# A change to a kernel

A Trainium2 kernel in raw Bass. Each change is traced through the code before it is run; then its result is given, and at the end why.

## The inputs

From the reference program:

~~~python
kernel_name = 'mk_conv_seq_d2_conv_nchw512_r4_beae93'
~~~

The reference program's inputs, by name, type and shape:

~~~text
x: float32 [16, 128, 32, 32]
L0_conv_norm_w: float32 [128]
L0_conv_norm_b: float32 [128]
L0_conv_qkv_w: float32 [384, 128]
L0_conv_qkv_b: float32 [384]
L0_conv_proj_w: float32 [128, 128]
L0_conv_proj_b: float32 [128]
L1_conv_norm1_w: float32 [1, 128, 1, 1]
L1_conv_conv_w: float32 [128, 128]
L1_conv_conv_b: float32 [128]
L1_conv_norm2_w: float32 [1, 128, 1, 1]
L1_conv_ffn_w1: float32 [512, 128]
L1_conv_ffn_b1: float32 [512]
L1_conv_ffn_w2: float32 [128, 512]
L1_conv_ffn_b2: float32 [128]
~~~

## The kernel

This version passes the check below. Parts that the changes do not touch are left out, as marked.

~~~python
import concourse.bass as bass
from concourse import mybir
from contextlib import ExitStack
IMAGES, C, PIXELS = 16, 128, 1024
HEADS, GROUPS, HIDDEN = 8, 32, 512
CH = C // HEADS
HALF = 512
NT = PIXELS // HALF
NK = PIXELS // 128
UNIT_HEADS = 4
UNITS = IMAGES * HEADS // UNIT_HEADS
STEPS = NT * NK
# ... lines 13 to 29 stand in the diff
    if isinstance(value, int) and value <= 0:
        return
    eng.wait_ge(sem, value)
def settled(eng, sem, value):
    eng.wait_ge(sem, value)
def held(eng, value):
    if not is_number(value):
        eng.compute_val(value)
    return value
def is_number(v):
    return isinstance(v, int)
def score_head(k):
    return 2 * (k // 2) + 1 - k % 2
def images_until(b):
    return min(b + 1, IMAGES) if is_number(b) else b + 1
def is_first(b):
    return is_number(b) and b == 0
def has_image(b):
    return not is_number(b) or 0 <= b < IMAGES
def has_unit(u):
    return not is_number(u) or 0 <= u < UNITS
# ... lines 51 to 56 left out
def build(nc, d):
    fp32, fp32r = mybir.dt.float32, mybir.dt.float32r
    ALU, ACT, AX = mybir.AluOpType, mybir.ActivationFunctionType, mybir.AxisListType
    with ExitStack() as ctx:
        def sb(name, shape, dt=fp32):
            return ctx.enter_context(nc.sbuf_tensor(name, shape, dt))
# ... lines 63 to 69 stand in the diff
        hid = sb("hid", [128, PIXELS])
        q_full, k_full = sb("q_full", [128, PIXELS]), sb("k_full", [128, PIXELS])
        q_high, q_low = sb("q_high", [128, PIXELS], fp32r), sb("q_low", [128, PIXELS], fp32r)
        k_high, k_low = sb("k_high", [128, PIXELS], fp32r), sb("k_low", [128, PIXELS], fp32r)
        raw = sb("raw", [128, PIXELS])
        attn = sb("attn", [128, PIXELS])
        inv_den = sb("inv_den", [128, PIXELS])
        den = sb("den", [128, PIXELS // CH])
        inv = sb("inv", [128, PIXELS // CH])
# ... lines 79 to 89 stand in the diff
        g_mean, g_dev, g_square, g_mix, g_var, g_rstd, g_scale, g_tmp, g_shift, gn_eps, neg_half, settle = (
            gn[:, i:i + 1] for i in range(12))
        wconv = sb("wconv", [128, C])
        wconv_high, wconv_low = sb("wconv_high", [128, C], fp32r), sb("wconv_low", [128, C], fp32r)
# ... lines 94 to 100 stand in the diff
        def act2(t, m):
            return probs[:, HB * t + m, :]
        averager = sb("averager", [128, 32])
        rms_in, rms_out, mean_eps, eps, neg_halves = (sb(name, [128, 16]) for name in (
            "rms_in", "rms_out", "mean_eps", "eps", "neg_halves"))
        psum = ctx.enter_context(nc.psum_tensor("psum", [128, 8, HALF], fp32))
# ... lines 107 to 113 stand in the diff
            return psum[:, n, :] if fills(b) else misc
        weights_in, x_in = sem("weights_in"), [sem(f"x_in{n}") for n in range(4)]
        x_rest_in = sem("x_rest_in")
        setup_done, stacks_set = sem("setup_done"), sem("stacks_set")
        stack_in, rows_in = sem("stack_in"), sem("rows_in")
        heads_in, inv_out, inv_in = sem("heads_in"), sem("inv_out"), sem("inv_in")
# ... lines 120 to 135 stand in the diff
        ffn_weights_in, ffn_setup = sem("ffn_weights_in"), sem("ffn_setup")
        squares1, squares2, sums_ready, sums_taken = (
            sem("squares1"), sem("squares2"), sem("sums_ready"), sem("sums_taken"))
        rms_in_done, mean_ready, rms_ready, rms_stored, inv1_in, inv2_in = (
            sem("rms_in_done"), sem("mean_ready"), sem("rms_ready"), sem("rms_stored"), sem("inv1_in"), sem("inv2_in"))
        weights_rounded, weights_split = sem("weights_rounded"), sem("weights_split")
        normed1_ready, normed2_ready = sem("normed1_ready"), sem("normed2_ready")
        act1_rounded, act1_split, normed2_rounded, normed2_split = (
            sem("act1_rounded"), sem("act1_split"), sem("normed2_rounded"), sem("normed2_split"))
        conv_ready, conv_taken, hidden_ready, act2_ready, ffn_ready, result_ready, result_out = (
            sem("conv_ready"), sem("conv_taken"), sem("hidden_ready"), sem("act2_ready"), sem("ffn_ready"),
            sem("result_ready"), sem("result_out"))
        def run(eng, slot, refine, activate=lambda c: None):
            def image(b, parity):
                for half in range(2):
                    slot(b, parity, half)
            for b in range(-2, 2):
                image(b, b % 2)
            for i in range(1, IMAGES // 2 - 1):
                for parity in range(2):
# ... lines 156 to 164 stand in the diff
            activate(-3)
            slot(IMAGES, 0, 0, 1)
            refine(-2)
            slot(IMAGES, 0, 0, 2)
            refine(-1)
            slot(IMAGES, 0, 0, 3)
            refine(0)
            for c in range(1, IMAGES - FIRST):
# ... lines 173 to 184 stand in the diff
        @block.sync
# ... lines 186 to 212 stand in the diff
                    rows = slice(CH * h, CH * h + CH)
                    sp.dma_start(attn[rows, :], raw[32 * g:32 * g + CH, :]).then_inc(heads_in, 16)
                    sp.dma_start(den[rows, :], raw[32 * g + CH:32 * g + CH + 1, :].rearrange(
# ... lines 216 to 264 stand in the diff
                else:
                    sp.wait_ge(attn_ready, IMAGES)
                    sp.dma_start(w12, d["w12"]).then_inc(ffn_weights_in, 16)
            def refine(c):
                if is_number(c) and c in (-FIRST, -1):
                    load_ffn_weights(c)
                made, stored = held(sp, c + (FIRST + 1)), held(sp, c * 16 + 16 * (FIRST + 1))
                used2, used1 = held(sp, c + CONV), held(sp, c + FIRST)
                if norms(c):
                    sp.wait_ge(sums_taken, made)
# ... lines 275 to 277 left out
                    sp.wait_ge(rms_ready, made)
                    sp.dma_start(d["rms"].rearrange("a (k f) -> (a k) f", f=16), rms_out[:, :]).then_inc(rms_stored, 16)
                    sp.wait_ge(rms_stored, stored)
                    if has_image(c + FIRST):
                        at_least(sp, normed1_ready, used1)
                        sp.dma_start(inv_rms1, d["rms"][1:2, :].broadcast_to([128, PIXELS])).then_inc(inv1_in, 16)
                    if has_image(c + CONV):
                        at_least(sp, normed2_ready, used2)
# ... lines 286 to 292 stand in the diff
            sp.wait_ge(stacks_set, 2)
# ... lines 294 to 304 stand in the diff
                nc.gpsimd.tensor_tensor(out=g_dev, in0=mean_var[:, 0:1], in1=g_mean,
                                        op=ALU.subtract).then_inc(gn_step, 1)
                pool.wait_ge(gn_step, step + 1)
                nc.gpsimd.tensor_tensor(out=g_square, in0=g_dev, in1=g_dev, op=ALU.mult).then_inc(gn_step, 1)
                pool.wait_ge(gn_step, step + 2)
                nc.gpsimd.tensor_tensor(out=g_mix, in0=g_square, in1=mean_var[:, 1:2], op=ALU.add).then_inc(gn_mix, 1)
            def scale_and_shift(b):
                step = (b + 2) * 5
                pool.wait_ge(gn_var, b + 3)
                nc.gpsimd.tensor_tensor(out=g_rstd, in0=g_var, in1=neg_half, op=ALU.pow).then_inc(gn_step, 1)
                pool.wait_ge(gn_step, step + 3)
# ... lines 316 to 318 left out
                pool.wait_ge(gn_step, step + 4)
                nc.gpsimd.tensor_tensor(out=g_tmp, in0=g_mean, in1=g_scale, op=ALU.mult).then_inc(gn_step, 1)
                pool.wait_ge(gn_step, step + 5)
                nc.gpsimd.tensor_tensor(out=g_shift, in0=params[:, NORM_B:NORM_B + 1], in1=g_tmp,
                                        op=ALU.subtract).then_inc(gn_scaled, 1)
                pool.wait_ge(gn_scaled, b + 3)
# ... lines 325 to 342 stand in the diff
                        nc.gpsimd.tensor_tensor(out=attn[:, :], in0=attn[:, :], in1=inv_den[:, :],
                                                op=ALU.mult).then_inc(attn_ready, 1)
                    if has_image(b - 1) and part in (None, 3):
                        for t in range(NT):
                            pool.wait_ge(proj_taken, (b - 1) * NT + (t + 1))
                            half_image = image_of_x(b - 1, HALF * t, HALF)
                            nc.gpsimd.tensor_tensor(out=half_image, in0=attn[:, HALF * t:HALF * t + HALF],
# ... lines 350 to 360 stand in the diff
                    at_least(pool, rms_stored, c * 16 + 16 * FIRST)
                    nc.gpsimd.tensor_tensor(out=mean_eps[:, :], in0=rms_in[:, :], in1=eps[:, :],
                                            op=ALU.add).then_inc(mean_ready, 1)
# ... lines 364 to 370 stand in the diff
            nc.gpsimd.memset(eps[:, :], RMS_EPS).then_inc(ffn_setup, 1)
            run(pool, slot, refine)
        @block.tensor
        def _(pe):
            def values_of(c, part):
                if part == 0:
                    pe.wait_ge(hid_ready, c + 1)
                for k in range(4):
                    chunk = 4 * part + k
                    last = nc.tensor.matmul(misc[:, 128 * k:128 * k + 128], hid[:, 128 * chunk:128 * chunk + 128],
                                            wv[:, :], start=True, stop=True)
                last.then_inc(v_ready, 1)
# ... lines 383 to 401 stand in the diff
                        nc.tensor.matmul(misc[:, 0:1], group_mean[:, :], mean_var[:, 0:1],
                                         start=True, stop=True).then_inc(gn_mean, 1)
                    if s == 4 and has_image(b + 1):
# ... lines 405 to 407 left out
                    if s == 6 and has_image(b + 1):
                        pe.wait_ge(v_full, b * 2 + 3)
                        values_of(b + 1, 1)
                    if s == 9 and has_image(c):
                        at_least(pe, v_full, b * 2 + 4)
                        pe.wait_ge(gn_mix, b + 3)
                        nc.tensor.matmul(misc[:, 0:1], group_mean[:, :], g_mix, start=True, stop=True).then_inc(gn_group, 1)
# ... lines 415 to 421 stand in the diff
                            pe.wait_ge(proj_taken, b * 2 - 1)
                        nc.tensor.matmul(misc, wp[:, :], attn[:, HALF * t:HALF * t + HALF],
# ... lines 424 to 434 stand in the diff
                    weight, t = ((wq, 0), (wq, 1), (wk, 0), (wk, 1))[n]
                    nc.tensor.matmul(qk_bank(b, n), weight[:, :], hid[:, HALF * t:HALF * t + HALF],
# ... lines 437 to 463 stand in the diff
                if lo == 0:
                    pe.wait_ge(probs_ready, u * TILES + (4 * s + 4))
                    if chunk == 0:
                        at_least(pe, acc_taken, u * NT + s // NK)
                    if s == 0 and half == 0:
                        pe.wait_ge(v_full, u + 2)
                for k in range(UNIT_HEADS):
                    g = score_head(k)
                    last = nc.tensor.matmul(acc[32 * g:32 * g + 32, lo:hi],
# ... lines 473 to 476 left out
                if hi == HALF:
                    last.then_inc(pv_done, 1)
            def weigh_before(u, parity, half, s, lo, hi):
                if s == 0:
                    if has_unit(u - 1):
                        if half == 0:
                            weigh_values(u - 1, 1 - parity, 1, STEPS - 1, lo, hi)
                        else:
                            weigh_values(u - 1, parity, 0, STEPS - 1, lo, hi)
                elif has_unit(u):
                    weigh_values(u, parity, half, s - 1, lo, hi)
            def slot(b, parity, half, part=None):
                u = b * 2 + half
                for s in steps_of(part):
# ... lines 491 to 497 stand in the diff
                            side_jobs(b, parity, half, s)
                        if k == middle and not broken:
                            weigh_before(u, parity, half, s, 0, QUARTER)
                    weigh_before(u, parity, half, s, 0 if broken else QUARTER, HALF)
            def product(out, weights, high, low):
# ... lines 503 to 506 left out
            def convolve(c, t):
# ... lines 508 to 511 left out
                product(psum[:, CONV_BANKS[t], :], (wconv_high[:, :], wconv_low[:, :]),
                        act1_high[:, half], act1_low[:, half]).then_inc(conv_ready, 1)
# ... lines 514 to 522 left out
            def down(c, t):
                at_least(pe, result_ready, c * NT + t)
                for m in range(HB):
                    pe.wait_ge(act2_ready, c * (NT * HB) + (t * HB + m + 1))
                    at = HIDDEN + 128 * m
# ... lines 528 to 567 left out
            pe.wait_ge(weights_in, 16 * WEIGHT_DMAS)
            pe.wait_ge(setup_done, 3)
            nc.tensor.matmul(misc[:, 0:1], wp[:, :], params[:, V_B:V_B + 1], start=True, stop=True).then_inc(bias_ready, 1)
# ... lines 571 to 573 left out
        def _(act):
            def clear_acc(u, s):
                if s % NK == 1 and has_unit(u if s > 1 else u - 1):
                    t = 0 if s > 1 else 1
                    v = u if s > 1 else u - 1
                    act.wait_ge(pv_done, v * STEPS + NK * (t + 1))
                    at_least(act, heads_in, v * (16 * HEAD_DMAS))
# ... lines 581 to 592 stand in the diff
                    nc.scalar.copy(g_mean, misc[:, 0:1]).then_inc(mean_taken, 1)
                if half == 0 and s == 9 and k == 3 and has_image(b + 2):
                    act.wait_ge(gn_group, b + 3)
                    nc.scalar.activation(g_var, misc[:, 0:1], ACT.Identity, bias=gn_eps).then_inc(gn_var, 1)
                if half == 0 and s in (4, 6) and k == 3 and has_image(b + 1):
                    part = (s - 4) // 2
                    act.wait_ge(v_ready, b * 2 + 3 + part)
                    at_least(act, pv_done, u * STEPS)
                    nc.scalar.copy(values[:, 1 - parity, 4 * part:4 * part + 4, :, 0:CH],
                                   misc.rearrange("p (k h i) -> p k h i", k=4, i=CH)).then_inc(v_full, 1)
                if half == 0 and s in (13, 15) and k == 3 and has_image(b - 1):
                    t = (s - 13) // 2
                    act.wait_ge(proj_ready, (b - 1) * NT + (t + 1))
                    nc.scalar.activation(attn[:, HALF * t:HALF * t + HALF], misc, ACT.Identity,
                                         bias=out_bias[:, :]).then_inc(proj_taken, 1)
                if half == 1 and s in QK_STEPS and k == 3 and has_image(b + 2):
                    n = QK_STEPS.index(s)
# ... lines 610 to 622 stand in the diff
                    clear_acc(u, s)
                    for k in range(UNIT_HEADS):
                        if has_unit(u):
                            tile = u * TILES + 4 * s + k
                            act.wait_ge(scores_ready, tile + 1)
                            if k == 0:
                                at_least(act, pv_done, u * STEPS + (s - 1))
                            nc.scalar.activation(probs[:, tile % 8, :], psum[:, tile % BANKS, :],
                                                 ACT.Exp, scale=SCALE).then_inc(probs_ready, 1)
                        side_jobs(b, parity, half, s, k)
            def gelu_hidden(c, t):
                for m in range(HB):
                    act.wait_ge(hidden_ready, c * (NT * HB) + (t * HB + m + 1))
                    if m == 0:
                        at_least(act, ffn_ready, c * NT + (t - 1))
                    nc.scalar.activation(act2(t, m), psum[:, HIDDEN_BANKS[m], :], ACT.Gelu,
                                         bias=params[:, FFN_B1 + m:FFN_B1 + m + 1]).then_inc(act2_ready, 1)
# ... lines 640 to 649 left out
            def refine(c):
# ... lines 651 to 657 left out
                if has_image(c + CONV):
                    act.wait_ge(conv_taken, (c + CONV) * NT + NT)
                    at_least(act, sums_ready, c + FIRST)
                    nc.scalar.activation(square2, image_of_x(c + CONV), ACT.Square).then_inc(squares2, 1)
# ... lines 662 to 667 left out
                if has_image(c + CONV - 1):
                    act.wait_ge(normed2_ready, c + CONV)
                    at_least(act, hidden_ready, (c + CONV - 1) * (NT * HB))
                    nc.scalar.copy(normed2_high, normed2).then_inc(normed2_rounded, 1)
            act.wait_ge(weights_in, 16 * WEIGHT_DMAS)
            act.wait_ge(setup_done, 3)
            run(act, slot, refine, activate)
            store(IMAGES - 1)
# ... lines 676 to 725 stand in the diff
                nc.vector.tensor_copy(high, full).then_inc(weights_rounded, 1)
                dve.wait_ge(weights_rounded, n)
                nc.vector.tensor_tensor(out=low, in0=full, in1=high.bitcast(fp32),
                                        op=ALU.subtract).then_inc(weights_split, 1)
            def convolved(c, t):
                dve.wait_ge(conv_ready, c * NT + (t + 1))
# ... lines 732 to 734 left out
            def activate(c):
                dve.wait_ge(act1_rounded, c + FIRST)
                nc.vector.tensor_tensor(out=act1_low, in0=act1, in1=act1_high.bitcast(fp32),
                                        op=ALU.subtract).then_inc(act1_split, 1)
# ... lines 739 to 800 left out
def kernel(x, L0_conv_norm_w, L0_conv_norm_b, L0_conv_qkv_w, L0_conv_qkv_b, L0_conv_proj_w, L0_conv_proj_b,
# ... lines 802 to 816 left out
    for at, v in ((NORM_W, L0_conv_norm_w), (NORM_B, L0_conv_norm_b), (Q_B, split_b[0]), (K_B, split_b[1]), (V_B, value_b),
                  (PROJ_B, L0_conv_proj_b), (RMS1_W, L1_conv_norm1_w), (CONV_B, L1_conv_conv_b),
                  (RMS2_W, L1_conv_norm2_w), (FFN_B2, L1_conv_ffn_b2)):
        columns[at] = flat(v)
    for m in range(HB):
        columns[FFN_B1 + m] = flat(L1_conv_ffn_b1)[128 * m:128 * m + 128]
    arrays = {
        "x": np.asarray(x).reshape(IMAGES, C, PIXELS),
        "params": np.stack(columns, axis=1),
# ... lines 826 to 832 stand in the diff
    }
    arrays = {k: np.ascontiguousarray(v) for k, v in arrays.items()}
    nc = bacc.Bacc("TRN2", target_bir_lowering=False, num_devices=1)
    fp32 = mybir.dt.float32
    d = {k: nc.dram_tensor(f"in_{k}", v.shape, fp32, kind="ExternalInput").ap() for k, v in arrays.items()}
    d["out"] = nc.dram_tensor("out", (IMAGES, C, PIXELS), fp32, kind="ExternalOutput").ap()
# ... lines 839 to 843 left out
~~~

## The check

Each version is built for the chip and then run in the instruction-level simulator with its race detector on. The run must end, and the outputs must be finite and agree with the reference within bounds. A version can fail by a data race, a semaphore race, a deadlock, NaN or inf, wrong values, a read of memory that it has not written, or a refusal by the build. The simulator fills memory that was never written with NaN and refuses most reads of bytes that still belong to an earlier tile. The race detector takes semaphore waits and drains, with what follows from them, as order. Queue order serves between TensorE's matmuls and transposes, except in the row-tile case below; on another engine it does not order a compute instruction's write after an earlier compute instruction's read, whatever the distance. It also counts as data races, when nothing orders them, two engines on one PSUM bank and 32-partition quadrant, reads included; two matmuls from different row tiles of one tiling mode into one bank and quadrant; and two Pool instructions in which different Q7 cores both read or both write the same 16 partitions, the cores being counted from each operand's start partition. A wait on an engine's compute instruction covers its earlier compute instructions. Most reads of SBUF or PSUM bytes last written under another tensor's name are refused, padding included.

## Change 1, to the kernel above

~~~diff
--- before.py
+++ after.py
@@ -13,17 +13,17 @@
 RING = 4
 ROWS = 64
 MAX_ROW = ROWS - 2
-LEAD = 6
+LEAD = 13
 BANKS = 3
 TILES = 4 * STEPS
 GN_EPS, RMS_EPS = 1e-5, 1e-8
-STACK_DMAS, ROW_DMAS, HEAD_DMAS, WEIGHT_DMAS = 12, 8, 8, 7
+STACK_DMAS, ROW_DMAS, HEAD_DMAS, WEIGHT_DMAS = 18, 2, 8, 6
 SCALE = 1.0 / CH ** 0.5
 HB = HIDDEN // 128
 CONV, FIRST = 2, 4
 QUARTER = 256
-QK_STEPS = (3, 6, 10, 14)
-SIDE_STEPS = ((3, 4, 6, 9, 11, 13, 15), (3, 6, 10, 11, 14))
+QK_STEPS = (3, 6, 10, 13)
+SIDE_STEPS = ((3, 4, 6, 9, 13, 15), QK_STEPS)
 (NORM_W, NORM_B, Q_B, K_B, PROJ_B, RMS1_W, CONV_B, RMS2_W, FFN_B2, V_B, FFN_B1) = range(11)
 PARAMS = FFN_B1 + HB
 def at_least(eng, sem, value):
@@ -63,7 +63,7 @@
         def sem(name):
             return ctx.enter_context(nc.semaphore(name))
         x, params = sb("x_sb", [128, IMAGES, PIXELS]), sb("params_sb", [128, PARAMS])
-        q_stack = sb("q_stack", [128, RING, 2, PIXELS], fp32r)
+        q_stack = sb("q_stack", [128, RING, NT, 2, HALF], fp32r)
         k_stack = sb("k_stack", [128, RING, 2, PIXELS], fp32r)
         probs = sb("probs", [128, 8, HALF])
         values = sb("values", [128, 2, NK, HEADS, 32])
@@ -79,11 +79,11 @@
         wq, wk, wv = sb("wq", [128, C]), sb("wk", [128, C]), sb("wv", [128, C])
         wp = sb("wp", [128, C])
         out_bias = sb("out_bias", [128, 1])
-        group_mean, identity = sb("group_mean", [128, C]), sb("identity", [128, C])
-        maxes = sb("maxes", [128, 32, 2])
-        neg_max = sb("neg_max", [128, 32])
-        row_full = sb("row_full", [32, 128])
-        row_high, row_low = sb("row_high", [32, 128], fp32r), sb("row_low", [32, 128], fp32r)
+        group_mean = sb("group_mean", [128, C])
+        maxes = sb("maxes", [128, NT, 2, 8, 2])
+        neg_max = sb("neg_max", [128, 2, 8])
+        parts = sb("parts", [128, 2, 2, 8], fp32r)
+        rows = sb("rows", [32, 128], fp32r)
         stats = sb("stats", [128, 2, 6])
         mean_var = sb("mean_var", [128, 2])
         gn = sb("gn", [128, 12])
@@ -94,7 +94,8 @@
         w1_high, w1_low = q_high[:, 0:HIDDEN], q_low[:, 0:HIDDEN]
         square1, square2, normed2 = k_full[:, :], hid[:, :], q_full[:, :]
         normed1, act1 = k_high[:, :].bitcast(fp32), k_low[:, :].bitcast(fp32)
-        act1_high, act1_low, normed2_high, normed2_low = (q_stack[:, place, i, :] for place in range(2) for i in range(2))
+        act1_high, act1_low, normed2_high, normed2_low = (
+            q_stack[:, place, i, :, :].rearrange("p a f -> p (a f)") for place in range(2) for i in range(2))
         old_values = values[:, 0, :, :, :].rearrange("p k h i -> p (k h i)")
         inv_rms1, sums = old_values[:, 0:PIXELS], old_values[:, PIXELS:PIXELS + HALF]
         inv_rms2, w12, result = raw[:, :], inv_den[:, :], attn[:, :]
@@ -107,7 +108,7 @@
         acc, misc = psum[:, 6, :], psum[:, 7, :]
         HIDDEN_BANKS, CONV_BANKS, SUMS_BANK, OUT_BANK = (0, 1, 2, 7), (3, 4), 5, 6
         def steps_of(part):
-            return {None: range(STEPS), 0: range(2), 1: range(2, 6), 2: range(6, 10), 3: range(10, STEPS)}[part]
+            return {None: range(STEPS), 0: range(2), 1: range(2, 7), 2: range(7, 13), 3: range(13, STEPS)}[part]
         def fills(b):
             return is_number(b) and b == -2
         def qk_bank(b, n):
@@ -120,16 +121,16 @@
         stats_ready, gn_stats, gn_mean, gn_mix, gn_group, gn_var = (
             sem("stats_ready"), sem("gn_stats"), sem("gn_mean"), sem("gn_mix"), sem("gn_group"), sem("gn_var"))
         gn_scaled = sem("gn_scaled")
-        hid_ready, qk_ready, qk_full, split_done = (
-            sem("hid_ready"), sem("qk_ready"), sem("qk_full"), sem("split_done"))
+        hid_ready, qk_ready, qk_full, qk_high, split_done = (
+            sem("hid_ready"), sem("qk_ready"), sem("qk_full"), sem("qk_high"), sem("split_done"))
         v_ready, v_full = sem("v_ready"), sem("v_full")
-        max_ready, max_taken, neg_max_ready, max_turned, rows_ready = (
-            sem("max_ready"), sem("max_taken"), sem("neg_max_ready"), sem("max_turned"), sem("rows_ready"))
+        max_ready, max_taken, neg_max_ready, high_ready, parts_ready, rows_ready = (
+            sem("max_ready"), sem("max_taken"), sem("neg_max_ready"), sem("high_ready"), sem("parts_ready"),
+            sem("rows_ready"))
         scores_ready, probs_ready, pv_done, acc_taken = (
             sem("scores_ready"), sem("probs_ready"), sem("pv_done"), sem("acc_taken"))
         inv_ready, attn_ready, proj_ready, proj_taken = (
             sem("inv_ready"), sem("attn_ready"), sem("proj_ready"), sem("proj_taken"))
-        row_high_ready = sem("row_high_ready")
         bias_ready, bias_taken = sem("bias_ready"), sem("bias_taken")
         mean_taken = sem("mean_taken")
         gn_step, added = sem("gn_step"), sem("added")
@@ -156,9 +157,10 @@
                     image(i * 2 + parity, parity)
             image(IMAGES - 2, 0)
             slot(IMAGES - 1, 1, 0)
+            for part in range(2):
+                slot(IMAGES - 1, 1, 1, part)
             refine(-4)
-            for part in range(3):
-                slot(IMAGES - 1, 1, 1, part)
+            slot(IMAGES - 1, 1, 1, 2)
             refine(-3)
             slot(IMAGES - 1, 1, 1, 3)
             slot(IMAGES, 0, 0, 0)
@@ -173,12 +175,10 @@
                 refine(c)
             for c in range(IMAGES - FIRST, IMAGES):
                 refine(c)
-        def max_item(u, parity, half, s):
-            if s + LEAD < STEPS:
-                return u + 1, (2 * parity + half + 1) % RING, s + LEAD
-            return u + 2, (2 * parity + half + 2) % RING, s + LEAD - STEPS
+        def max_item(u, s):
+            return divmod(u * STEPS + s + LEAD, STEPS)
         def max_tile(u, s, k):
-            return u * TILES + TILES + 4 * (LEAD + s) + k
+            return 4 * (u * STEPS + s + LEAD) + k
         def image_of_x(b, lo=0, n=PIXELS):
             return x[:, one(b), lo:lo + n].squeeze(1)
         block = ctx.enter_context(nc.Block())
@@ -186,27 +186,30 @@
         def _(sp):
             def load_x(b, signal):
                 sp.dma_start(x[:, b, :], d["x"][b]).then_inc(signal, 16)
-            def stack(q_rounded, rounded, split, parity, half):
+            def stack(c, half):
                 for ready, count, pieces in (
-                        (qk_full, q_rounded, ((q_stack, 0, q_high), (q_stack, 1, q_high))),
-                        (qk_full, rounded, ((k_stack, 0, k_high), (k_stack, 2, k_high))),
-                        (split_done, split, ((q_stack, 2, q_low), (k_stack, 1, k_low)))):
+                        (qk_high, 2 * c + 1, ((q_stack, 0, q_high), (q_stack, 1, q_high))),
+                        (qk_high, 2 * c + 2, ((k_stack, 0, k_high), (k_stack, 2, k_high))),
+                        (split_done, 2 * c + 2, ((q_stack, 2, q_low), (k_stack, 1, k_low)))):
                     sp.wait_ge(ready, count)
                     for dst, n, part in pieces:
                         for j in range(2):
-                            rows = slice(64 * half + 32 * j, 64 * half + 32 * j + 32)
+                            lines = slice(64 * half + 32 * j, 64 * half + 32 * j + 32)
                             at = ROWS * j + CH * n
-                            sp.dma_start(dst[at:at + CH, 2 * parity + half, :, :].bitcast(fp32),
-                                         part[rows, :].bitcast(fp32)).then_inc(stack_in, 16)
-            def maximum_rows(parity, half):
-                for p in range(2):
-                    for j in range(2):
-                        head = 2 * p + j
-                        for n, src in enumerate((row_high, row_low)):
-                            at = ROWS * j + MAX_ROW + n
-                            row = q_stack[at:at + 1, 2 * parity + half, p, :].bitcast(fp32)
-                            sp.dma_start(row.rearrange("o (k f) -> o k f", f=128),
-                                         src[NK * head:NK * head + NK, :].bitcast(fp32)).then_inc(rows_in, 16)
+                            if dst is k_stack:
+                                sp.dma_start(k_stack[at:at + CH, (2 * c + half) % RING, :, :].bitcast(fp32),
+                                             part[lines, :].bitcast(fp32)).then_inc(stack_in, 16)
+                                continue
+                            for t in range(NT):
+                                sp.dma_start(q_stack[at:at + CH, (2 * c + half) % RING, t, :, :].bitcast(fp32),
+                                             part[lines, HALF * t:HALF * t + HALF].bitcast(fp32)).then_inc(stack_in, 16)
+            def maximum_rows(v, t):
+                sp.wait_ge(rows_ready, NT * v + t + 1)
+                for j in range(2):
+                    at = ROWS * j + MAX_ROW
+                    row = q_stack[at:at + 2, v % RING, t, :, :].bitcast(fp32).rearrange("n p f -> n (p f)")
+                    sp.dma_start(row.rearrange("n (k f) -> n k f", f=128),
+                                 rows[16 * j:16 * j + 16, :].bitcast(fp32)).then_inc(rows_in, 16)
             def heads(half):
                 for g in range(UNIT_HEADS):
                     h = UNIT_HEADS * half + g
@@ -216,49 +219,34 @@
                         "o (k f) -> o k f", k=CH)).then_inc(heads_in, 16)
             def slot(b, parity, half, part=None):
                 u = b * 2 + half
-                scored = held(sp, u * TILES)
-                taken, placed = held(sp, u * NT), held(sp, (u - 1) * (16 * HEAD_DMAS))
-                turned, rowed = held(sp, u + 2), held(sp, (u + 1) * (16 * ROW_DMAS))
-                if half == 0:
-                    q_rounded, rounded, split = held(sp, b * 4 + 6), held(sp, b * 4 + 8), held(sp, b * 2 + 4)
-                    stacked = held(sp, (b + 1) * (2 * 16 * STACK_DMAS) + 16 * STACK_DMAS)
-                    inverted, written, projected = held(sp, b), held(sp, b * 16), held(sp, (b - 1) * NT)
-                else:
-                    q_rounded, rounded, split = held(sp, b * 4 + 10), held(sp, b * 4 + 12), held(sp, b * 2 + 6)
-                    stacked = held(sp, (b + 2) * (2 * 16 * STACK_DMAS))
-                    inverted, projected = held(sp, b), held(sp, b * NT)
-                if part in (2, 3):
-                    return
                 if has_unit(u - 1) and part in (None, 0):
-                    at_least(sp, acc_taken, taken)
+                    at_least(sp, acc_taken, u * NT)
                     if half == 1:
-                        at_least(sp, added, projected)
-                        at_least(sp, inv_ready, inverted)
-                    at_least(sp, heads_in, placed)
+                        at_least(sp, added, b * NT)
+                        at_least(sp, inv_ready, b)
+                    at_least(sp, heads_in, (u - 1) * (16 * HEAD_DMAS))
                     heads(1 - half)
-                if half == 0 and has_image(b + 1):
-                    at_least(sp, scores_ready, scored)
-                    at_least(sp, stack_in, stacked)
-                    stack(q_rounded, rounded, split, 1 - parity, 1)
                 if is_first(b) and half == 0:
                     for n in range(4, IMAGES):
                         load_x(n, x_rest_in)
+                if has_unit(u) and part in (None, 1):
+                    maximum_rows(u, 1)
                 if half == 0 and has_image(b - 1) and part in (None, 1):
-                    sp.wait_ge(inv_ready, inverted)
-                    at_least(sp, proj_ready, projected)
+                    sp.wait_ge(inv_ready, b)
+                    at_least(sp, proj_ready, (b - 1) * NT)
                     sp.dma_start(d["inv"].rearrange("h (k f) -> (h k) f", k=CH), inv[:, :]).then_inc(inv_out, 16)
-                    sp.wait_ge(inv_out, written)
+                    sp.wait_ge(inv_out, b * 16)
                     for h in range(HEADS):
                         sp.dma_start(inv_den[CH * h:CH * h + CH, :],
                                      d["inv"][h:h + 1, :].broadcast_to([CH, PIXELS])).then_inc(inv_in, 16)
+                if half == 0 and has_image(b + 1):
+                    at_least(sp, scores_ready, u * TILES)
+                    stack(b + 1, 1)
                 if has_unit(u + 1):
-                    sp.wait_ge(rows_ready, turned)
-                    at_least(sp, rows_in, rowed)
-                    maximum_rows(parity if half == 0 else 1 - parity, 1 - half)
+                    maximum_rows(u + 1, 0)
                 if half == 1 and has_image(b + 2):
-                    at_least(sp, scores_ready, scored)
-                    at_least(sp, stack_in, stacked)
-                    stack(q_rounded, rounded, split, parity, 0)
+                    at_least(sp, scores_ready, u * TILES)
+                    stack(b + 2, 0)
             def load_ffn_weights(c):
                 if c == -FIRST:
                     sp.dma_start(wconv[:, :], d["wconv"]).then_inc(ffn_weights_in, 16)
@@ -286,7 +274,7 @@
                         sp.dma_start(inv_rms2, d["rms"][0:1, :].broadcast_to([128, PIXELS])).then_inc(inv2_in, 16)
             load_x(0, x_in[0])
             for tile, name in ((wq, "wq"), (wk, "wk"), (wv, "wv"), (wp, "wp"), (group_mean, "group_mean"),
-                               (identity, "identity"), (params, "params")):
+                               (params, "params")):
                 sp.dma_start(tile[:, :], d[name]).then_inc(weights_in, 16)
             for n in range(1, 4):
                 load_x(n, x_in[n])
@@ -294,11 +282,14 @@
             run(sp, slot, refine)
         @block.gpsimd
         def _(pool):
-            def maximum_parts(turned):
-                pool.wait_ge(row_high_ready, turned)
-                at_least(pool, rows_in, (turned - 1) * (16 * ROW_DMAS))
-                nc.gpsimd.tensor_tensor(out=row_low[:, :], in0=row_full[:, :], in1=row_high[:, :].bitcast(fp32),
-                                        op=ALU.subtract).then_inc(rows_ready, 1)
+            def maximum_parts(v, t):
+                n = NT * v + t
+                pool.wait_ge(neg_max_ready, n + 1)
+                at_least(pool, rows_ready, n)
+                nc.gpsimd.tensor_copy(parts[:, :, 0, :], neg_max[:, :, :]).then_inc(high_ready, 1)
+                pool.wait_ge(high_ready, n + 1)
+                nc.gpsimd.tensor_tensor(out=parts[:, :, 1, :], in0=neg_max[:, :, :], in1=parts[:, :, 0, :].bitcast(fp32),
+                                        op=ALU.subtract).then_inc(parts_ready, 1)
             def group_statistics(b):
                 step = (b + 2) * 5
                 pool.wait_ge(mean_taken, b + 3)
@@ -325,18 +316,23 @@
                 at_least(pool, v_ready, (b + 2) * 2)
                 nc.gpsimd.tensor_scalar(hid[:, :], image_of_x(b + 2), g_scale, g_shift,
                                         op0=ALU.mult, op1=ALU.add).then_inc(hid_ready, 1)
-            def low_part(full, high, low, made):
-                pool.wait_ge(qk_full, made)
+            def split(full, high, low, c, n):
+                pool.wait_ge(qk_full, 4 * c + 2 * n + 2)
+                at_least(pool, stack_in, c * (2 * 16 * STACK_DMAS))
+                nc.gpsimd.tensor_copy(high[:, :], full[:, :]).then_inc(qk_high, 1)
+                pool.wait_ge(qk_high, 2 * c + n + 1)
                 nc.gpsimd.tensor_tensor(out=low[:, :], in0=full[:, :], in1=high[:, :].bitcast(fp32),
                                         op=ALU.subtract).then_inc(split_done, 1)
             def slot(b, parity, half, part=None):
                 u = b * 2 + half
+                if has_unit(u) and part in (None, 1):
+                    maximum_parts(u, 1)
                 if half == 0:
                     if has_image(b + 2):
                         group_statistics(b)
                         scale_and_shift(b)
                     if has_unit(u + 1):
-                        maximum_parts(u + 2)
+                        maximum_parts(u + 1, 0)
                     if has_image(b - 1) and part in (None, 2):
                         pool.wait_ge(inv_in, b * (16 * HEADS))
                         pool.wait_ge(heads_in, b * (2 * 16 * HEAD_DMAS))
@@ -350,11 +346,11 @@
                                                     in1=half_image, op=ALU.add).then_inc(added, 1)
                 if half == 1:
                     if has_image(b + 2):
-                        low_part(q_full, q_high, q_low, (b + 2) * 4 + 2)
+                        split(q_full, q_high, q_low, b + 2, 0)
                     if has_unit(u + 1):
-                        maximum_parts(u + 2)
+                        maximum_parts(u + 1, 0)
                     if has_image(b + 2):
-                        low_part(k_full, k_high, k_low, (b + 2) * 4 + 4)
+                        split(k_full, k_high, k_low, b + 2, 1)
             def refine(c):
                 if norms(c):
                     pool.wait_ge(rms_in_done, c * 64 + 64 * (FIRST + 1))
@@ -364,7 +360,7 @@
                     pool.wait_ge(mean_ready, c + (FIRST + 1))
                     nc.gpsimd.tensor_tensor(out=rms_out[:, :], in0=mean_eps[:, :], in1=neg_halves[:, :],
                                             op=ALU.pow).then_inc(rms_ready, 1)
-            nc.gpsimd.memset(q_stack[:, :, :, :].bitcast(fp32), 0.0).then_inc(stacks_set, 1)
+            nc.gpsimd.memset(q_stack[:, :, :, :, :].bitcast(fp32), 0.0).then_inc(stacks_set, 1)
             pool.wait_ge(weights_in, 16 * WEIGHT_DMAS)
             pool.wait_ge(setup_done, 3)
             nc.gpsimd.memset(neg_halves[:, :], -0.5).then_inc(ffn_setup, 1)
@@ -383,19 +379,8 @@
             def side_jobs(b, parity, half, s):
                 u = b * 2 + half
                 c = b + 2
-                if s == 11 and has_unit(u + 1):
-                    pe.wait_ge(neg_max_ready, u + 2)
-                    at_least(pe, row_high_ready, u + 1)
-                    if half == 0:
-                        at_least(pe, v_full, images_until(b + 1) * 2)
-                        at_least(pe, gn_var, images_until(b + 2))
-                    else:
-                        at_least(pe, qk_full, b * 4 + 11 if has_image(b + 2) else images_until(b + 2) * 4)
-                    at_least(pe, proj_taken, images_until(b - 2 + half) * NT)
-                    nc.tensor.transpose(misc[0:32, 0:128], neg_max[:, :], identity[:, :]).then_inc(max_turned, 1)
                 if half == 0:
                     if s == 3 and (has_image(c) or has_image(b + 1)):
-                        at_least(pe, row_high_ready, u + 1)
                         at_least(pe, qk_full, images_until(b + 1) * 4)
                     if s == 3 and has_image(c):
                         pe.wait_ge(gn_stats, b + 3)
@@ -415,7 +400,8 @@
                     if s in (13, 15) and has_image(b - 1):
                         t = (s - 13) // 2
                         if t == 0:
-                            at_least(pe, row_high_ready, min(u + 2, UNITS) if is_number(u) else u + 2)
+                            at_least(pe, gn_var, images_until(b + 2))
+                            at_least(pe, v_full, images_until(b + 1) * 2)
                             at_least(pe, proj_taken, (b - 1) * 2)
                             pe.wait_ge(attn_ready, b)
                         else:
@@ -424,11 +410,10 @@
                                          start=True, stop=True).then_inc(proj_ready, 1)
                 elif s in QK_STEPS and has_image(c):
                     n = QK_STEPS.index(s)
-                    if n == 3:
-                        at_least(pe, row_high_ready, min(u + 2, UNITS))
                     if n == 0:
                         pe.wait_ge(hid_ready, b + 3)
-                        at_least(pe, row_high_ready, u + 1)
+                        at_least(pe, gn_var, b + 3)
+                        at_least(pe, v_full, images_until(b + 1) * 2)
                         at_least(pe, proj_taken, images_until(b - 1) * NT)
                     elif not fills(b):
                         pe.wait_ge(qk_full, b * 4 + (8 + n))
@@ -437,27 +422,29 @@
                                      start=True, stop=True).then_inc(qk_ready, 1)
             def wait_for_bank(tile, freed):
                 at_least(pe, freed, tile - BANKS + 1)
-            def maximum_scores(u, parity, half, s, k):
-                unit, place, step = max_item(u, parity, half, s)
+            def maximum_scores(u, s, k):
+                unit, step = max_item(u, s)
+                place = unit % RING
                 if not has_unit(unit):
                     return
                 j, key_half, p, chunk, tile = k % 2, k // 2, step % 2, step // 2, max_tile(u, s, k)
-                rows = slice(ROWS * j, ROWS * j + MAX_ROW)
+                used = slice(ROWS * j, ROWS * j + MAX_ROW)
                 if step == 0 and k == 0:
                     pe.wait_ge(stack_in, unit * (16 * STACK_DMAS) + 16 * STACK_DMAS)
                 wait_for_bank(tile, max_taken)
-                nc.tensor.matmul(psum[:, BANKS + tile % BANKS, :], q_stack[rows, place, p, 128 * chunk:128 * chunk + 128],
-                                 k_stack[rows, place, p, HALF * key_half:HALF * key_half + HALF],
+                nc.tensor.matmul(psum[:, BANKS + tile % BANKS, :],
+                                 q_stack[used, place, chunk // 4, p, 128 * (chunk % 4):128 * (chunk % 4) + 128],
+                                 k_stack[used, place, p, HALF * key_half:HALF * key_half + HALF],
                                  start=True, stop=True).then_inc(max_ready, 1)
             def scores(u, place, s, k):
                 head, t, chunk, tile = score_head(k), s // NK, s % NK, u * TILES + 4 * s + k
-                rows = slice(ROWS * (head % 2), ROWS * (head % 2) + ROWS)
+                used = slice(ROWS * (head % 2), ROWS * (head % 2) + ROWS)
                 p = head // 2
-                if s == 0 and k == 0:
-                    pe.wait_ge(rows_in, u * (16 * ROW_DMAS) + 16 * ROW_DMAS)
+                if chunk == 0 and k == 0:
+                    pe.wait_ge(rows_in, (NT * u + t + 1) * (16 * ROW_DMAS))
                 wait_for_bank(tile, probs_ready)
-                nc.tensor.matmul(psum[:, tile % BANKS, :], k_stack[rows, place, p, 128 * chunk:128 * chunk + 128],
-                                 q_stack[rows, place, p, HALF * t:HALF * t + HALF],
+                nc.tensor.matmul(psum[:, tile % BANKS, :], k_stack[used, place, p, 128 * chunk:128 * chunk + 128],
+                                 q_stack[used, place, t, p, :],
                                  start=True, stop=True).then_inc(scores_ready, 1)
             def weigh_values(u, parity, half, s, lo, hi):
                 chunk = s % NK
@@ -491,7 +478,7 @@
                     broken = s in SIDE_STEPS[half]
                     middle = 2 if s % NK == 1 and not broken else 1
                     for k in range(4):
-                        maximum_scores(u, parity, half, s, k)
+                        maximum_scores(u, s, k)
                         if has_unit(u):
                             scores(u, 2 * parity + half, s, k)
                         if k == 1 and broken:
@@ -581,12 +568,6 @@
                     nc.scalar.copy(raw[:, HALF * t:HALF * t + HALF], acc).then_inc(acc_taken, 1)
             def side_jobs(b, parity, half, s, k):
                 u = b * 2 + half
-                if s == 11 and k == 3 and has_unit(u + 1):
-                    act.wait_ge(max_turned, u + 2)
-                    at_least(act, rows_ready, u + 1)
-                    at_least(act, rows_in, (u + 1) * (16 * ROW_DMAS))
-                    nc.scalar.copy(row_full[:, :], misc[0:32, 0:128])
-                    nc.scalar.copy(row_high[:, :], misc[0:32, 0:128]).then_inc(row_high_ready, 1)
                 if half == 0 and s == 3 and k == 3 and has_image(b + 2):
                     act.wait_ge(gn_mean, b + 3)
                     at_least(act, gn_scaled, b + 2)
@@ -610,13 +591,9 @@
                     act.wait_ge(qk_ready, b * 4 + (9 + n))
                     if n == 0:
                         at_least(act, split_done, (b + 2) * 2)
-                        at_least(act, stack_in, (b + 2) * (2 * 16 * STACK_DMAS))
-                    full, high, bias = ((q_full, q_high, Q_B), (k_full, k_high, K_B))[n // 2]
-                    half_image = slice(HALF * (n % 2), HALF * (n % 2) + HALF)
-                    for out in (full, high):
-                        last = nc.scalar.activation(out[:, half_image], qk_bank(b, n), ACT.Identity,
-                                                    bias=params[:, bias:bias + 1])
-                    last.then_inc(qk_full, 1)
+                    full, bias = ((q_full, Q_B), (k_full, K_B))[n // 2]
+                    nc.scalar.activation(full[:, HALF * (n % 2):HALF * (n % 2) + HALF], qk_bank(b, n), ACT.Identity,
+                                         bias=params[:, bias:bias + 1]).then_inc(qk_full, 1)
             def slot(b, parity, half, part=None):
                 u = b * 2 + half
                 for s in steps_of(part):
@@ -676,50 +653,69 @@
             act.wait_ge(result_out, 16 * IMAGES)
         @block.vector
         def _(dve):
-            def take_maxima(u, parity, half, s):
-                unit, _, step = max_item(u, parity, half, s)
-                if not has_unit(unit):
-                    return
-                for k in range(4):
-                    j, key_half, p, chunk = k % 2, k // 2, step % 2, step // 2
-                    dve.wait_ge(max_ready, max_tile(u, s, k) + 1)
-                    if step == 0 and k == 0:
-                        at_least(dve, neg_max_ready, unit)
-                    nc.vector.tensor_reduce(maxes[:, (2 * p + j) * NK + chunk, key_half:key_half + 1],
-                                            psum[:, BANKS + max_tile(u, s, k) % BANKS, :], axis=AX.X, op=ALU.max).then_inc(max_taken, 1)
-                if step == STEPS - 1:
-                    dve.wait_ge(max_taken, unit * TILES + TILES)
-                    at_least(dve, max_turned, unit)
-                    nc.vector.tensor_reduce(neg_max[:, :], maxes[:, :, :], axis=AX.X, op=ALU.max,
-                                            negate=True).then_inc(neg_max_ready, 1)
+            def close_half(n):
+                dve.wait_ge(max_taken, (n + 1) * (TILES // NT))
+                at_least(dve, parts_ready, n)
+                nc.vector.tensor_reduce(neg_max[:, :, :], maxes[:, n % NT, :, :, :], axis=AX.X, op=ALU.max,
+                                        negate=True).then_inc(neg_max_ready, 1)
+            def turn_half(n):
+                dve.wait_ge(parts_ready, n + 1)
+                at_least(dve, rows_in, n * (16 * ROW_DMAS))
+                for q in range(4):
+                    last = nc.vector.transpose(
+                        rows[:, 32 * q:32 * q + 32].bitcast(fp32),
+                        parts[32 * q:32 * q + 32, :, :, :].rearrange("q j n c -> q (j n c)").bitcast(fp32))
+                last.then_inc(rows_ready, 1)
+            def take_maxima(u, s):
+                unit, step = max_item(u, s)
+                half_unit = NT * unit + step // NK
+                closes = step % NK == 0 and has_unit((half_unit - 1) // NT)
+                if has_unit(unit):
+                    for k in range(4):
+                        j, key_half, p, chunk = k % 2, k // 2, step % 2, step // 2
+                        dve.wait_ge(max_ready, max_tile(u, s, k) + 1)
+                        if step % NK == 0 and k == 0:
+                            at_least(dve, neg_max_ready, half_unit - 1)
+                        nc.vector.tensor_reduce(maxes[:, chunk // 4, j, 4 * p + chunk % 4, key_half:key_half + 1],
+                                                psum[:, BANKS + max_tile(u, s, k) % BANKS, :],
+                                                axis=AX.X, op=ALU.max).then_inc(max_taken, 1)
+                        if closes and k == 1:
+                            close_half(half_unit - 1)
+                elif closes:
+                    close_half(half_unit - 1)
+                if step % NK == 1 and has_unit((half_unit - 1) // NT):
+                    turn_half(half_unit - 1)
+            def statistics(c, t):
+                if c < 4:
+                    dve.wait_ge(x_in[c], 16)
+                else:
+                    dve.wait_ge(x_rest_in, 16 * (IMAGES - 4))
+                at_least(dve, gn_stats, c)
+                nc.vector.bn_stats(stats[:, t, :], image_of_x(c, HALF * t, HALF)).then_inc(stats_ready, 1)
+            def statistics_of_both(c):
+                dve.wait_ge(stats_ready, 2 * c + 2)
+                at_least(dve, gn_mix, c)
+                nc.vector.memset(settle, 0.0)
+                nc.vector.bn_aggr(mean_var[:, :], stats[:, :, :].rearrange("p a b -> p (a b)")).then_inc(gn_stats, 1)
             def side_jobs(b, parity, half, s):
-                c = b + 2
-                if half == 1:
-                    return
-                if s < NT and has_image(c):
-                    t = s
-                    if is_number(c) and c < 4:
-                        dve.wait_ge(x_in[c], 16)
-                    else:
-                        dve.wait_ge(x_rest_in, 16 * (IMAGES - 4))
-                    nc.vector.bn_stats(stats[:, t, :], image_of_x(c, HALF * t, HALF)).then_inc(stats_ready, 1)
-                if s == 1 and has_image(c):
-                    dve.wait_ge(stats_ready, b * 2 + 6)
-                    at_least(dve, gn_mix, b + 2)
-                    nc.vector.memset(settle, 0.0)
-                    nc.vector.bn_aggr(mean_var[:, :], stats[:, :, :].rearrange("p a b -> p (a b)")).then_inc(gn_stats, 1)
-                    if fills(b):
-                        nc.vector.memset(k_stack[:, :, :, :].bitcast(fp32), 1.0).then_inc(stacks_set, 1)
-                if s == 5 and has_image(b - 1):
+                if half == 1 and has_image(b + 3):
+                    if s in (3, 6):
+                        statistics(b + 3, s // 6)
+                    if s == 7:
+                        statistics_of_both(b + 3)
+                if half == 0 and fills(b) and s == 0:
+                    statistics(0, 0)
+                    statistics(0, 1)
+                    statistics_of_both(0)
+                    nc.vector.memset(k_stack[:, :, :, :].bitcast(fp32), 1.0).then_inc(stacks_set, 1)
+                if half == 0 and s == 6 and has_image(b - 1):
                     dve.wait_ge(heads_in, b * (2 * 16 * HEAD_DMAS))
                     at_least(dve, inv_out, (b - 1) * 16)
                     nc.vector.reciprocal(inv[:, :], den[:, :]).then_inc(inv_ready, 1)
             def slot(b, parity, half, part=None):
                 u = b * 2 + half
-                if half == 0 and has_image(b + 2):
-                    at_least(dve, gn_stats, b + 2)
                 for s in steps_of(part):
-                    take_maxima(u, parity, half, s)
+                    take_maxima(u, s)
                     side_jobs(b, parity, half, s)
             def split_weights(n, full, high, low):
                 dve.wait_ge(ffn_weights_in, 16 * n)
@@ -826,7 +822,6 @@
         "wq": split_w[0], "wk": split_w[1], "wv": value_w,
         "wp": np.asarray(L0_conv_proj_w).T,
         "group_mean": np.where(group[:, None] == group[None, :], np.float32(GROUPS / C), np.float32(0)).astype(np.float32),
-        "identity": np.eye(C, dtype=np.float32),
         "wconv": np.asarray(L1_conv_conv_w).T,
         "w12": np.concatenate([np.asarray(L1_conv_ffn_w1).T, np.asarray(L1_conv_ffn_w2).reshape(C, HB, 128).transpose(
             2, 1, 0).reshape(128, HIDDEN)], axis=1),
~~~

### Trace

1. Hunks in order.
 - Constants: LEAD 6 to 13, STACK_DMAS 18, ROW_DMAS 2, WEIGHT_DMAS 6, new QK_STEPS and SIDE_STEPS.
 - `q_stack` gains an NT dimension. `maxes` and `neg_max` are reshaped, `parts` and `rows` replace `row_full`, `row_high` and `row_low`, and `identity` goes. The act1/normed2 views are rearranged.
 - `steps_of` and `run` get new part boundaries, and `refine(-4)` moves earlier.
 - Semaphores `qk_high`, `high_ready` and `parts_ready` come in; `max_turned` and `row_high_ready` go.
 - SP: `stack`, `maximum_rows` and `slot` are rewritten, and the `stack_in` and `rows_in` waits before issue are dropped.
 - Pool: `maximum_parts(v, t)` and `split` now do the rounding. PE: the transpose into bank 7 goes. ACT: only the full-precision q/k are written. DVE: `close_half`, `turn_half` and the statistics moved one slot earlier. Host: `identity` is gone.

2. DMA counts. Per unit, `stack` issues 2 pieces x 2 j x 2 t = 8 for q_high, 2 x 2 = 4 for k_high, then 4 for q_low and 2 for k_low: 18, matching STACK_DMAS. `maximum_rows` issues 2 per half. The weights are wq, wk, wv, wp, group_mean and params: 6. All close.

3. Indices of the maxima. `divmod(u * STEPS + s + LEAD, STEPS)` with STEPS = 16: unit 0 step 0 comes at u=-1, s=3; steps 13 to 15 of unit 0 come at u=0, s=0 to 2. Half 0 closes at step 8, k=1, in slot u-1, s=11, and turns at s=12. Half 1 closes at slot u, s=3, and turns at s=4. Scores need half 0 at s=0 and half 1 at s=8, so both lie ahead. For unit 31, half 1 closes through `elif closes` at u=31, s=3, and turns at s=4; part 1 is `range(2, 7)`, and Pool and SP run theirs in part 1. This closes.

4. Half-unit chain. `maxes` is overwritten after `neg_max_ready >= half_unit - 1`, which is the closing of half_unit-2, its earlier owner. `neg_max` is rewritten after `parts_ready >= n`, and `parts` after `rows_ready >= n`. `rows` is rewritten after `rows_in >= n*32`. Since SP issues the rows of n+1 only after `rows_ready >= n+2`, which follows that DVE wait, two row batches cannot share `rows_in` in flight. Dropping SP's own `rows_in` wait is covered by this chain.

5. Layout and operands. `parts` flattens to 16j + 8n + c, and four 32 by 32 transposes put partition block q in columns 32q. SP reads `rows[16 * j:16 * j + 16, :]` as two rows of 8 x 128, the (p, chunk) order of `4 * p + chunk % 4`. The DVE transpose works on 32 by 32 blocks by the Trainium skill's VectorE page, which fits. The Pool operands are all SBUF. The view [2, 8, 128] against [16, 128] has equal element counts; whether the builder takes it rests on unseen code.

6. `stack_in`, first trips. The removed line was `at_least(sp, stack_in, stacked)`, which at b=-1, half 0 demanded one full stack before the next was issued. New order on SP: slot u=-3 (b=-2, half 1) runs `stack(0, 0)`, unit 0, 18 DMAs. Slot u=-2 (b=-1, half 0) then skips heads, rows and inv (units -3 and -2 and image -2 do not exist), calls `at_least(sp, scores_ready, -128)`, which returns at once, and runs `stack(0, 1)`, unit 1. Its waits are qk_high 1, qk_high 2 and split_done 2, all already met for unit 0. Can unit 1's 18 DMAs be issued while unit 0's are in flight? Nothing on SP forbids it.

7. The consumer of those counts. PE at u=-1, s=3 waits `stack_in, unit * (16 * STACK_DMAS) + 16 * STACK_DMAS`, which is 288 for unit 0. With 36 DMAs outstanding on one semaphore, up to 576 increments may arrive, and any 288 satisfy the wait. The Trainium skill's DMA page says completion is not FIFO per issuing engine, and that two DMAs in flight on one semaphore let a wait pass before the earlier one has landed. So queue order on SP does not settle it. PE would then read place 0 of `q_stack` and `k_stack` without an order after unit 0's writes.

8. Does another engine supply the order? Pool's `split` has `at_least(pool, stack_in, c * (2 * 16 * STACK_DMAS))`: for c=1 it waits 576, so image 1's stacks follow both stacks of image 0. That orders across images only. Between halves 0 and 1 of one image Pool makes no such wait: both read the same q_high, q_low, k_high and k_low.

9. Middle trip, u=4 (b=2, half 0). Unit 6 was stacked in slot 3; unit 7 is stacked in slot 4, after `scores_ready >= 256` and `rows_ready >= 10` from `maximum_rows(4, 1)`. The latter follows maxima of unit 5 at steps 0 and 1, hence `stack_in` for unit 5 (6 x 288). Neither of these implies unit 6's landing, but before it issues unit 7 SP also waits for `inv_out >= 32`, for a copy that runs on all 16 engines behind unit 6's. So PE's wait for unit 6 does not have the same ambiguity in steady state.

10. Reuse of the ring. Unit u+3 lands in place (u-1) % 4 after all scores of unit u-1, and that unit's maxima ended earlier. So overwriting is safe; only completion counting is open.

11. Remaining places. The statistics wait for `gn_stats >= c` before rewriting `stats`, and for `gn_mix >= c` before `mean_var`. ACT overwrites q_full and k_full after `split_done`. PE's bank 7 users now wait on `gn_var`, `v_full` and `proj_taken`, replacing the removed transpose waits. Pool's order per slot (half 1 parts, statistics, half 0 parts, normalisation) meets DVE's order of s=4, 11 and 12 with no cycle: PE waits for `attn_ready` only at s=13.

12. Weighing. The certain structural fault is the lost `stack_in` wait: the threshold 288, and unit 2's threshold after it, can be met by increments of different stacks. It shows at unit 0, before any score exists. The forecast is a semaphore race; the same lines could also be reported as a data race on `q_stack`/`k_stack`, and a build objection to the row DMA shape is a lesser possibility.

Verdict before the run: it fails with a semaphore race (chance of passing: 12 in 100).

### Result

The version failed with a semaphore race.

~~~text
SemaphoreRace: PE (I-2721) waits for semaphore $108 stack_in >= 288, which can be met by SP (I-64) (incremented it to 16), SP (I-65) (incremented it to 32), SP (I-66) (incremented it to 48), SP (I-67) (incremented it to 64), SP (I-68) (incremented it to 80), SP (I-69) (incremented it to 96), SP (I-70) (incremented it to 112), SP (I-71) (incremented it to 128), SP (I-73) (incremented it to 144), SP (I-74) (incremented it to 160), SP (I-75) (incremented it to 176), SP (I-76) (incremented it to 192), SP (I-78) (incremented it to 208), SP (I-79) (incremented it to 224), SP (I-80) (incremented it to 240), SP (I-81) (incremented it to 256), SP (I-82) (incremented it to 272), SP (I-83) (incremented it to 288) and also by SP (I-68) (incremented it to 80), SP (I-69) (incremented it to 96), SP (I-70) (incremented it to 112), SP (I-71) (incremented it to 128), SP (I-73) (incremented it to 144), SP 
~~~

## Trying a fix

Steps 6 and 7 already found this: PE (I-2721) waits for `stack_in >= 288`, which SP (I-64) to (I-83) can meet, or also SP increments starting at (I-68); the message is cut there. A repair must make each unit's copies start after all earlier units have landed.

~~~diff
--- before.py
+++ after.py
@@ -188,4 +188,5 @@
                 sp.dma_start(x[:, b, :], d["x"][b]).then_inc(signal, 16)
             def stack(c, half):
+                at_least(sp, stack_in, (2 * c + half) * (16 * STACK_DMAS))
                 for ready, count, pieces in (
                         (qk_high, 2 * c + 1, ((q_stack, 0, q_high), (q_stack, 1, q_high))),
~~~

Every batch of 18 copies now starts after the full count of all earlier batches, 288 for unit 1 and 576 for unit 2, so no later increment can stand in for an earlier one. The copies waited for are already issued, so the new wait closes no cycle. `rows_in` is ordered through the wait in `turn_half`. The remaining risk is a second fault in bank 7, the moved statistics or the tail, partly in unseen lines. Chance of passing: 77 in 100.

The patched version passed the check.

The run confirms the repair in the simulator; it was not run on a chip. The patch cures the fault by restoring the dropped order, at the cost of overlap between the copies of an image's two halves. The sentence "A repair must make each unit's copies start after all earlier units have landed" is too strong: copies issued after PE's wait for the earlier unit would be safe too, and so would a separate semaphore for each half, with every wait on `stack_in` changed to match. No other printed place needs mending.

## Why change 1 failed

The rule comes from the message and the Trainium skill's DMA page: increments outside the set of DMA increments that a wait counts must be ordered after that wait or after the counted ones. Before the change, `at_least(sp, stack_in, stacked)` gave the second order. A chip is exposed to stale `q_stack` or `k_stack` reads; the page measured stale reads on trn2 with a shared semaphore.

The trace in hindsight. Steps 6 and 7 decided it. One side remark is false: step 1 says that `refine(-4)` moves earlier, but the diff puts it after parts 0 and 1 of `slot(IMAGES - 1, 1, 1, part)`, where before it came ahead of part 0, so it moves later. The verdict does not rest on that.

Recounted: 8 + 4 + 4 + 2 = 18 DMAs; 576 for Pool's wait at c=1; in step 9, 256 scores, `rows_ready` 10 and 6 x 288 = 1728. Step 4's closing of `rows_in` holds: `turn_half(n + 1)` waits for all batches up to n before `rows_ready` reaches n + 2. The patched version passed with no further `rows_in` wait.

Step 5 left the builder's acceptance of the row DMA shape to unseen code; the patched version keeps that DMA, so it builds. Step 12's alternative report, a data race, is not what came first.

To carry over. When a change removes the issuing engine's wait on a DMA semaphore, check for each wait that counts earlier batches whether every later batch is issued after that wait, or after all the increments that it counts; here Pool's wait covered batches of different images but not the two halves of one image.
